# A change to a kernel

A Trainium2 kernel in raw Bass. Each change is traced through the code before it is run; then its result is given, and at the end why.

## The inputs

From the reference program:

~~~python
kernel_name = 'mk_adj_preln_d2_adj_r2_1cca96'
~~~

The reference program's inputs, by name, type and shape:

~~~text
x: float32 [32, 256, 256]
adj: int32 [32, 256, 256]
L0_gnn_W: float32 [256, 256]
L0_gnn_a: float32 [512, 1]
L1_gnn_W1: float32 [256, 512]
L1_gnn_att_src1: float32 [4, 128]
L1_gnn_att_dst1: float32 [4, 128]
L1_gnn_b1: float32 [512]
L1_gnn_W2: float32 [512, 256]
L1_gnn_att_src2: float32 [1, 256]
L1_gnn_att_dst2: float32 [1, 256]
L1_gnn_b2: float32 [256]
~~~

## The kernel

This version passes the check below. Parts that the changes do not touch are left out, as marked.

~~~python
from contextlib import ExitStack
import concourse.bass as bass
from concourse import mybir
ALU = mybir.AluOpType
ACT = mybir.ActivationFunctionType
F32 = mybir.dt.float32
BF16 = mybir.dt.bfloat16
I32 = mybir.dt.int32
P = 128
FAR = float(2 ** 53)
HUGE = 3.0e38
SLOPE = 0.2
EPS = 1e-5
class Graph:
    def __init__(self, pair, offset):
        self.pair, self.offset = pair, offset
        self.side = offset % 2
# ... lines 18 to 23 left out
    def count(self, each=1, part=None):
        part = each if part is None else part
        return self.pair * (2 * each) + (self.offset * each + part)
    def count_side(self, each=16):
        return self.pair * each + (self.offset // 2 + 1) * each
    def exists(self):
        return not isinstance(self.pair, int) or self.offset >= 0
def gat_kernel(nc, x, adj, W0, a0, W1, as1, ad1, b1, W2, as2, ad2, b2, out):
    G, NN, D = x.shape
    H, F = as1.shape
    T = NN // P
    KC = D // P
    assert T == 2 and KC == 2 and F == P and H * F == 512 and G % 2 == 0 and W2.shape[1] == D
# ... lines 37 to 39 left out
    with ExitStack() as ctx:
# ... lines 41 to 48 left out
        w0 = sb("w0", [P, KC, D + 2])
        w1 = sb("w1", [P, KC, H * F])
        w2 = sb("w2", [P, H, D + 2])
        a0_bc = sb("a0_bc", [P, 2, D])
        a1_bc = sb("a1_bc", [P, 2, H * F])
        a2_bc = sb("a2_bc", [P, 2, D])
        wa1 = sb("wa1", [P, KC, 2 * H])
        wa_prod = sb("wa_prod", [P, D])
        b1c = sb("b1c", [P, H])
        b1m1 = sb("b1m1", [P, H])
        b2_bc = sb("b2_bc", [P, D])
        ident = sb("ident", [P, P])
        ident_h = sb("ident_h", [P, P], BF16)
        no_self = sb("no_self", [P, T, NN], BF16)
        neg_half = sb("neg_half", [P, T])
        x_sb = two("x_sb", [P, T, D])
        adj_sb = two("adj_sb", [P, T, NN], I32)
        edges = two("edges", [P, T, NN], BF16)
# ... lines 67 to 71 left out
        h0 = two("h0", [P, T, D])
        h0T = two("h0T", [P, KC, NN])
        neg = two("neg", [P, T, NN], BF16)
        neg1 = two("neg1", [P, T, NN], BF16)
        cols0 = two("cols0", [P, T, 2])
        src0 = two("src0", [P, NN])
        s0 = two("s0", [P, T, NN])
        shift0 = two("shift0", [P, T])
        den0 = two("den0", [P, T])
        rden0 = two("rden0", [P, T])
        p0 = two("p0", [P, T, NN])
        wh = two("wh", [P, T, D])
        pos = two("pos", [P, T, D])
        x1a = two("x1a", [P, T, D])
        x1 = two("x1", [P, T, D])
        stats1 = two("stats1", [P, T, 6])
        mv1 = two("mv1", [P, T, 2])
        veps1 = two("veps1", [P, T])
        rstd1 = two("rstd1", [P, T])
        h1 = two("h1", [P, T, D])
        h1T = two("h1T", [P, KC, NN])
        x1b = two("x1b", [P, T, D])
        cols1 = two("cols1", [P, T, 2 * H])
        xl1 = two("xl1", [P, T, H * F])
        src1 = two("src1", [P, H, NN])
# ... lines 97 to 102 left out
        p1T = two("p1T", [P, H, T * NN])
# ... lines 104 to 106 left out
        xl2 = two("xl2", [P, T, D + 2])
        src2 = two("src2", [P, NN])
        s2 = two("s2", [P, T, NN])
        shift2 = two("shift2", [P, T])
        den2 = two("den2", [P, T])
        rden2 = two("rden2", [P, T])
        p2 = two("p2", [P, T, NN])
        p2T = two("p2T", [P, T * NN])
        y = two("y", [P, T, D])
        tr = [bank("tr0"), bank("tr1")]
        mm = [bank("mm0"), bank("mm1")]
        bc = [bank("bc0"), bank("bc1")]
        ps_w = bank("ps_w")
        ps_c = bank("ps_c")
        wh_bank = [ps_w, ps_c]
        c1_ps = ps_c[:, 512 - 2 * H * T:].rearrange("p (t c) -> p t c", t=T)
        w0_in, w1_in, w2_in = sem("w0_in"), sem("w1_in"), sem("w2_in")
        x_in = [sem("x_in0"), sem("x_in1")]
        adj_in = [sem("adj_in0"), sem("adj_in1")]
        out_done = [sem("out_done0"), sem("out_done1")]
        const_step, const_ready = sem("const_step"), sem("const_ready")
        wa_step, wa0_ready, wa_ready = sem("wa_step"), sem("wa0_ready"), sem("wa_ready")
        edges_ready, stats_step, mv_ready = sem("edges_ready"), sem("stats_step"), sem("mv_ready")
        ln_step, h0_ready = sem("ln_step"), sem("h0_ready")
        h0T_ps, h0T_ready, edgesT_ps, neg_ready = sem("h0T_ps"), sem("h0T_ready"), sem("edgesT_ps"), sem("neg_ready")
        cols0_ready, wh_ps, wh_ready = sem("cols0_ready"), sem("wh_ps"), sem("wh_ready")
        bc0_ps, src0_ready, lk0_done, s0_ready = sem("bc0_ps"), sem("src0_ready"), sem("lk0_done"), sem("s0_ready")
        p0_ready, rden0_ready, neg1_ready = sem("p0_ready"), sem("rden0_ready"), sem("neg1_ready")
        hp_ps, pos_ready, x1a_done, x1_ready = sem("hp_ps"), sem("pos_ready"), sem("x1a_done"), sem("x1_ready")
        stats1_step, mv1_ready, veps1_done, rstd1_ready, h1_ready = (
            sem("stats1_step"), sem("mv1_ready"), sem("veps1_done"), sem("rstd1_ready"), sem("h1_ready"))
        h1T_ps, h1T_ready, x1b_ready = sem("h1T_ps"), sem("h1T_ready"), sem("x1b_ready")
        c1_ps_ready, cols1_ready, xl1_ps, xl1_ready = sem("c1_ps_ready"), sem("cols1_ready"), sem("xl1_ps"), sem("xl1_ready")
        bc1_ps, src1_ready, lk1_done, s1_ready = sem("bc1_ps"), sem("src1_ready"), sem("lk1_done"), sem("s1_ready")
        e1_ready, rden1_ready, p1_ready = sem("e1_ready"), sem("rden1_ready"), sem("p1_ready")
        p1T_ps, p1T_ready, o1_ps, ex_ready, rl_done, h2T_ready = (
            sem("p1T_ps"), sem("p1T_ready"), sem("o1_ps"), sem("ex_ready"), sem("rl_done"), sem("h2T_ready"))
        xl2_ps, xl2_ready = sem("xl2_ps"), sem("xl2_ready")
        bc2_ps, src2_ready, lk2_done, s2_ready = sem("bc2_ps"), sem("src2_ready"), sem("lk2_done"), sem("s2_ready")
        p2_ready, rden2_ready, p2T_ps, p2T_ready = sem("p2_ready"), sem("rden2_ready"), sem("p2T_ps"), sem("p2T_ready")
        o2_ps, y_ready = sem("o2_ps"), sem("y_ready")
        def run(eng, body, between=lambda: None):
            def step(t, pair=0):
                def graph(k):
# ... lines 151 to 159 stand in the diff
                step(4, pair)
            for t in range(G - 3, G + 1):
                step(t)
        held_dve, held_pool = sem("held_dve"), sem("held_pool")
        def hold(eng, signal, value, held):
            eng.wait_ge(signal, value)
            eng.sem_inc(held, 1)
        block = ctx.enter_context(nc.Block())
        @block.sync
        def _(sp):
            def load(g, k):
                sp.dma_start(x_sb[k][:], xv[g]).then_inc(x_in[k], 16)
                sp.dma_start(adj_sb[k][:], adjv[g]).then_inc(adj_in[k], 16)
            load(0, 0)
            sp.dma_start(w0[:, :, 0:D], W0.rearrange("(c p) f -> p c f", p=P)).then_inc(w0_in, 16)
            sp.dma_start(a0_bc[:], a0.rearrange("(s f) o -> o s f", s=2).broadcast_to([P, 2, D])).then_inc(w0_in, 16)
            load(1, 1)
            sp.dma_start(w1[:], W1.rearrange("(c p) f -> p c f", p=P)).then_inc(w1_in, 16)
            sp.dma_start(a1_bc[:, 0, :], as1.rearrange("(o h) f -> o (h f)", o=1).broadcast_to([P, H * F])).then_inc(w1_in, 16)
            sp.dma_start(a1_bc[:, 1, :], ad1.rearrange("(o h) f -> o (h f)", o=1).broadcast_to([P, H * F])).then_inc(w1_in, 16)
            sp.dma_start(w2[:, :, 0:D], W2.rearrange("(h p) f -> p h f", p=P)).then_inc(w2_in, 16)
            sp.dma_start(a2_bc[:, 0, :], as2.broadcast_to([P, D])).then_inc(w2_in, 16)
            sp.dma_start(a2_bc[:, 1, :], ad2.broadcast_to([P, D])).then_inc(w2_in, 16)
            sp.dma_start(b1c[:], b1.rearrange("(h p) -> p h", p=P), allow_slow_non_contiguous=True).then_inc(w2_in, 16)
            sp.dma_start(b2_bc[:], b2.rearrange("(o f) -> o f", o=1).broadcast_to([P, D])).then_inc(w2_in, 16)
            def body(A, C, B, N):
                if C:
                    sp.wait_ge(y_ready, C.count(T))
                    sp.dma_start(outv[C.index()], y[C.side][:]).then_inc(out_done[C.side], 16)
                if B and N and (not isinstance(N.pair, int) or N.offset < G - 1):
                    nxt = B + 2
                    sp.wait_ge(x1a_done, B.count())
                    sp.wait_ge(edges_ready, B.count())
                    sp.dma_start(x_sb[B.side][:], xv[nxt.index()]).then_inc(x_in[B.side], 16)
                    sp.dma_start(adj_sb[B.side][:], adjv[nxt.index()]).then_inc(adj_in[B.side], 16)
            run(sp, body)
            sp.wait_ge(out_done[0], 16 * (G // 2))
            sp.wait_ge(out_done[1], 16 * (G // 2))
        @block.gpsimd
        def _(pool):
            k = 0
            for t_, v in ((ident, 0.0), (ident_h, 0.0), (no_self, 1.0), (neg_half, -0.5)):
                pool.memset(t_[:], v).then_inc(const_step, 1)
            pool.wait_ge(const_step, 4)
            for t_, v in [(ident[:], 1.0), (ident_h[:], 1.0)] + [(no_self[:, t, t * P:(t + 1) * P], 0.0) for t in range(T)]:
                pool.affine_select(out=t_, in_=t_, compare_op=ALU.not_equal, fill=v, base=0,
                                   pattern=[[-1, P]], channel_multiplier=1).then_inc(const_ready, 1)
            def body(A, C, B, N):
                def scale_p(h):
                    pool.wait_ge(rden1_ready, A.count(H, h + 1))
                    pool.tensor_tensor(p1[a][:, h], e1[a][:, h], rden1[a][:, h, :].unsqueeze(2).to_broadcast([P, T, NN]),
                                       ALU.mult).then_inc(p1_ready, 1)
                if N:
                    n = N.side
                    if (N - 2).exists():
                        pool.wait_ge(edgesT_ps, (N - 2).count())
                    hold(pool, adj_in[n], N.count_side(), held_pool)
                    pool.tensor_scalar(edges[n][:], adj_sb[n][:], 0.0, None, ALU.is_gt).then_inc(edges_ready, 1)
# ... lines 218 to 223 stand in the diff
                    pool.tensor_scalar(nmean[n][:], mv[n][:, :, 0], -1.0, None, ALU.mult).then_inc(ln_step, 1)
# ... lines 225 to 234 stand in the diff
                    hold(pool, ln_step, N.count(3), held_pool)
                    for t in range(T):
# ... lines 237 to 251 stand in the diff
                        pool.wait_ge(y_ready, (A - 2).count(T))
                    for t in range(T):
                        pool.tensor_tensor(x1b[a][:, t, :], x1[a][:, t, :], b2_bc[:], ALU.add).then_inc(x1b_ready, 1)
            run(pool, body)
        @block.scalar
        def _(act):
            def body(A, C, B, N):
                if A:
                    a = A.side
                if B:
# ... lines 262 to 275 stand in the diff
                    act.copy(xl1[a][:, t, :], mm[t][:]).then_inc(xl1_ready, 1)
                def xl2_out(t):
                    act.wait_ge(xl2_ps, C.count(T, t + 1))
# ... lines 279 to 355 stand in the diff
            def fold(w, width, w_bc, dst, parts, start):
                n = start
                for c in range(w.shape[1]):
                    for s in range(2):
                        for h in range(parts):
                            cut = slice(h * width, (h + 1) * width)
                            if n:
                                dve.wait_ge(wa_step, n)
                            dve.tensor_tensor_reduce(wa_prod[:, 0:width], w[:, c, cut], w_bc[:, s, cut],
                                                     (1.0, 1.0 - SLOPE)[s], 0.0, ALU.mult, ALU.add,
                                                     dst[:, c, s * parts + h:s * parts + h + 1]).then_inc(wa_step, 1)
                            n += 1
                return n
            dve.wait_ge(w0_in, 32)
            folded = fold(w0, D, a0_bc, w0[:, :, D:], 1, 0)
            def softmax_head(lk_done, s_ready, g, each, first, ps, src, col, s, shift, mask):
                for t in range(T):
                    dve.scalar_tensor_tensor(out=s[:, t, :], in0=ps, scalar=col(t), in1=src,
                                             op0=ALU.add, op1=ALU.max).then_inc(lk_done, 1)
                hold(dve, lk_done, g.count(each, first + T), held_dve)
                for t in range(T):
                    dve.tensor_tensor_reduce(s[:, t, :], s[:, t, :], mask[:, t, :], -1.0, HUGE, ALU.add, ALU.min,
                                             shift(t)).then_inc(s_ready, 1)
            def body(A, C, B, N):
                if A:
                    a = A.side
                if B:
                    b = B.side
                if C:
                    c = C.side
                def head(h):
                    if h % 2 == 0:
                        dve.wait_ge(src1_ready, A.count(2, h // 2 + 1))
                    softmax_head(lk1_done, s1_ready, A, H * T, T * h, bc[1][:, (h % 2) * NN:(h % 2 + 1) * NN],
                                 src1[a][:, h, :], lambda t: cols1[a][:, t, H + h:H + h + 1], s1[a][:, h],
                                 lambda t: shift1[a][:, h, t:t + 1], neg1[a])
                def head_rden(h):
                    dve.wait_ge(e1_ready, A.count(H * T, T * h + 2))
                    dve.reciprocal(rden1[a][:, h, :], den1[a][:, h, :]).then_inc(rden1_ready, 1)
                def elu(h):
                    dve.wait_ge(ex_ready, A.count(H, h + 1))
                    dve.tensor_scalar(rl[a][:, h, :], mm[h % 2][:, 0:NN], b1m1[:, h:h + 1], -1.0,
                                      ALU.add, ALU.max).then_inc(rl_done, 1)
# ... lines 399 to 407 stand in the diff
                    for t in range(T):
                        dve.bn_stats(stats[n][:, t, :], x_sb[n][:, t, :]).then_inc(stats_step, 1)
                    if (N - 2).exists():
                        dve.wait_ge(h0_ready, (N - 2).count(T))
                    hold(dve, stats_step, N.count(T), held_dve)
# ... lines 413 to 452 stand in the diff
                                             in1=x_sb[b][:].rearrange("p t f -> p (t f)"),
                                             op0=ALU.mult, op1=ALU.add).then_inc(x1a_done, 1)
                    dve.wait_ge(x1a_done, B.count())
                    if (B - 2).exists():
                        dve.wait_ge(x1b_ready, (B - 2).count(T))
                    for t in range(T):
                        dve.tensor_tensor(x1[b][:, t, :], x1a[b][:, t, :], pos[b][:, t, :], ALU.add).then_inc(x1_ready, 1)
                    for t in range(T):
                        dve.wait_ge(x1_ready, B.count(T, t + 1))
                        dve.bn_stats(stats1[b][:, t, :], x1[b][:, t, :]).then_inc(stats1_step, 1)
                    hold(dve, stats1_step, B.count(T), held_dve)
# ... lines 464 to 471 stand in the diff
                    for t in range(T):
# ... lines 473 to 479 stand in the diff
                    dve.wait_ge(o2_ps, C.count())
                    if (C - 2).exists():
                        dve.wait_ge(out_done[c], (C - 2).count_side())
                    for t in range(T):
# ... lines 484 to 491 stand in the diff
                n = fold(w1, F, a1_bc, wa1, H, n)
                dve.wait_ge(w2_in, 16 * 5)
                n = fold(w2, D, a2_bc, w2[:, :, D:], 1, n)
                dve.tensor_scalar(b1m1[:], b1c[:], -1.0, None, ALU.add).then_inc(wa_step, 1)
                dve.wait_ge(wa_step, n + 1)
            run(dve, body, late_setup)
        FOLD0 = KC * 2
        FOLD_ALL = FOLD0 + KC * 2 * H + H * 2
        @block.tensor
        def _(pe):
            def turn(dst, src, width=P, eye=None):
                return pe.transpose(dst, src, (ident if eye is None else eye)[:])
            pe.wait_ge(const_ready, 4)
            pe.wait_ge(wa_step, FOLD0)
            def body(A, C, B, N):
                if A:
                    a = A.side
                if C:
# ... lines 510 to 527 stand in the diff
                    pe.wait_ge(p1T_ready, A.count(H, h + 1))
                    if h == 0:
                        pe.wait_ge(xl1_ready, A.count(T))
                    elif h >= 2:
                        pe.wait_ge(h2T_ready, A.count(H, h - 1))
                    for st in range(T):
                        last = pe.matmul(mm[h % 2][:, 0:NN], xl1[a][:, st, h * F:(h + 1) * F],
                                         p1T[a][:, h, st * NN:(st + 1) * NN], start=(st == 0), stop=(st == T - 1))
                    last.then_inc(o1_ps, 1)
                def spread(dst, col):
# ... lines 538 to 550 stand in the diff
                    for cc in range(KC):
                        last = pe.matmul(mm[t][:], h1T[a][:, cc, t * P:(t + 1) * P], w1[:, cc, :],
                                         start=(cc == 0), stop=(cc == KC - 1))
                    last.then_inc(xl1_ps, 1)
                def xl2_tile(t):
                    for h in range(H):
# ... lines 557 to 637 stand in the diff
                        pe.wait_ge(lk0_done, B.count(T))
                    else:
# ... lines 640 to 678 stand in the diff
def kernel(**inputs):
    import numpy as _np
    import concourse.bacc as _bacc
    from concourse import mybir as _mybir
    from concourse.bass_utils import run_bass_kernel_spmd as _run
    nc = _bacc.Bacc("TRN2", target_bir_lowering=False, num_devices=1)
    arrays, args = {}, []
    for name in _INS:
        a = _np.ascontiguousarray(inputs[name])
        arrays[f"in_{name}_dram"] = a
        args.append(nc.dram_tensor(f"in_{name}_dram", a.shape, _mybir.dt.from_np(a.dtype), kind="ExternalInput").ap())
    out = nc.dram_tensor("out_0_dram", inputs['x'].shape, _mybir.dt.float32, kind="ExternalOutput").ap()
    gat_kernel(nc, *args, out)
    r = _run(nc, [arrays], core_ids=[0])
    return r.results[0]["out_0_dram"]
~~~

## The check

Each version is built for the chip and then run in the instruction-level simulator with its race detector on. The run must end, and the outputs must be finite and agree with the reference within bounds. A version can fail by a data race, a semaphore race, a deadlock, NaN or inf, wrong values, a read of memory that it has not written, or a refusal by the build. The simulator fills memory that was never written with NaN and refuses most reads of bytes that still belong to an earlier tile.

## Change 1, to the kernel above

~~~diff
--- before.py
+++ after.py
@@ -151,9 +151,8 @@
                     return Graph(pair, k) if 0 <= k < G else None
                 body(graph(t), graph(t - 1), graph(t + 1), graph(t + 2))
             step(-2)
-            step(-1)
             between()
-            for t in (0, 1, 2):
+            for t in (-1, 0, 1, 2):
                 step(t)
             with eng.Fori(0, (G - 6) // 2) as pair:
                 step(3, pair)
@@ -218,6 +217,7 @@
                 if A:
                     a = A.side
                     scale_p(0)
+                    scale_p(1)
                 if N:
                     hold(pool, mv_ready, N.count(T), held_pool)
                     pool.tensor_scalar(veps[n][:], mv[n][:, :, 1], EPS, None, ALU.add).then_inc(ln_step, 1)
@@ -225,10 +225,14 @@
                     pool.wait_ge(ln_step, N.count(3, 2))
                     pool.tensor_tensor(rstd[n][:], veps[n][:], neg_half[:], ALU.pow).then_inc(ln_step, 1)
                 if A:
-                    scale_p(1)
-                if A:
                     scale_p(2)
                     scale_p(3)
+                if B:
+                    b = B.side
+                    hold(pool, mv1_ready, B.count(T), held_pool)
+                    pool.tensor_scalar(veps1[b][:], mv1[b][:, :, 1], EPS, None, ALU.add).then_inc(veps1_done, 1)
+                    pool.wait_ge(veps1_done, B.count())
+                    pool.tensor_tensor(rstd1[b][:], veps1[b][:], neg_half[:], ALU.pow).then_inc(rstd1_ready, 1)
                 if N:
                     if (N - 2).exists():
                         pool.wait_ge(h0T_ps, (N - 2).count())
@@ -237,15 +241,10 @@
                         pool.tensor_scalar(h0[n][:, t, :], x_sb[n][:, t, :], nmean[n][:, t:t + 1], rstd[n][:, t:t + 1],
                                            ALU.add, ALU.mult).then_inc(h0_ready, 1)
                 if B:
-                    b = B.side
                     if C:
                         pool.wait_ge(s2_ready, C.count(T))
                     pool.wait_ge(neg_ready, B.count())
                     pool.tensor_tensor(neg1[b][:], neg[b][:], no_self[:], ALU.mult).then_inc(neg1_ready, 1)
-                    hold(pool, mv1_ready, B.count(T), held_pool)
-                    pool.tensor_scalar(veps1[b][:], mv1[b][:, :, 1], EPS, None, ALU.add).then_inc(veps1_done, 1)
-                    pool.wait_ge(veps1_done, B.count())
-                    pool.tensor_tensor(rstd1[b][:], veps1[b][:], neg_half[:], ALU.pow).then_inc(rstd1_ready, 1)
                 if A:
                     pool.wait_ge(w2_in, 16 * 5)
                     if (A - 2).exists():
@@ -262,14 +261,16 @@
                     b = B.side
                 if C:
                     c = C.side
+                if N:
+                    n = N.side
                 def exps(h):
                     for t in range(T):
                         act.wait_ge(s1_ready, A.count(H * T, T * h + t + 1))
                         act.activation(e1[a][:, h, t, :], s1[a][:, h, t, :], ACT.Exp, bias=shift1[a][:, h, t:t + 1],
                                        scale=-1.0, accum_out=den1[a][:, h, t:t + 1]).then_inc(e1_ready, 1)
-                def scaled_src(k):
-                    act.wait_ge(bc1_ps, A.count(2, k + 1))
-                    act.mul(src1[a][:, 2 * k:2 * k + 2, :].rearrange("p h n -> p (h n)"), bc[1][:],
+                def scaled_src(g, k):
+                    act.wait_ge(bc1_ps, g.count(2, k + 1))
+                    act.mul(src1[g.side][:, 2 * k:2 * k + 2, :].rearrange("p h n -> p (h n)"), bc[1][:],
                             SLOPE).then_inc(src1_ready, 1)
                 def xl1_out(t):
                     act.wait_ge(xl1_ps, A.count(T, t + 1))
@@ -279,77 +280,74 @@
                     act.copy(xl2[c][:, t, :], mm[t][:, 0:D + 2]).then_inc(xl2_ready, 1)
                 def head_T(h):
                     act.wait_ge(p1T_ps, A.count(H, h + 1))
-                    act.copy(p1T[a][:, h, :], tr[h == 1][:]).then_inc(p1T_ready, 1)
+                    act.copy(p1T[a][:, h, :], tr[h % 2][:]).then_inc(p1T_ready, 1)
                 def head_exp(h):
                     act.wait_ge(o1_ps, A.count(H, h + 1))
                     act.activation(ex[a][:, h, :], mm[h % 2][:, 0:NN], ACT.Exp, bias=b1c[:, h:h + 1]).then_inc(ex_ready, 1)
-                if A:
-                    act.wait_ge(h1T_ps, A.count())
-                    act.activation(h1T[a][:].rearrange("p c n -> p (c n)"), tr[0][:], ACT.Relu).then_inc(h1T_ready, 1)
-                if B:
-                    act.wait_ge(h0T_ps, B.count())
-                    act.activation(h0T[b][:].rearrange("p c n -> p (c n)"), tr[1][:], ACT.Relu).then_inc(h0T_ready, 1)
-                    if (B - 2).exists():
-                        act.wait_ge(neg1_ready, (B - 2).count())
-                    act.wait_ge(edgesT_ps, B.count())
-                    act.activation(neg[b][:].rearrange("p t n -> p (t n)"), tr[0][:].bitcast(BF16)[:, 0:T * NN],
-                                   ACT.Copy, bias=-FAR, scale=FAR).then_inc(neg_ready, 1)
-                if A:
-                    scaled_src(0)
-                    exps(0)
-                if C:
-                    xl2_out(0)
-                if B:
-                    act.wait_ge(bc0_ps, B.count())
-                    act.mul(src0[b][:], bc[0][:, 0:NN], SLOPE).then_inc(src0_ready, 1)
-                if A:
-                    exps(1)
-                if C:
-                    xl2_out(1)
-                if A:
-                    scaled_src(1)
                 if B:
                     for t in range(T):
                         act.wait_ge(s0_ready, B.count(T, t + 1))
                         act.activation(p0[b][:, t, :], s0[b][:, t, :], ACT.Exp, bias=shift0[b][:, t:t + 1], scale=-1.0,
                                        accum_out=den0[b][:, t:t + 1]).then_inc(p0_ready, 1)
-                if A:
-                    xl1_out(0)
-                    head_T(0)
+                if C:
+                    xl2_out(0)
+                if A:
+                    exps(0)
                 if B:
                     act.wait_ge(rden0_ready, B.count())
                     for t in range(T):
                         act.activation(wh[b][:, t, :], wh_bank[t][:, 0:D], ACT.Copy,
                                        scale=rden0[b][:, t:t + 1]).then_inc(wh_ready, 1)
-                if A:
-                    exps(2)
-                    xl1_out(1)
-                if C:
-                    act.wait_ge(bc2_ps, C.count())
-                    act.mul(src2[c][:], bc[0][:, 0:NN], SLOPE).then_inc(src2_ready, 1)
-                if A:
-                    head_T(1)
+                if C:
+                    xl2_out(1)
+                if A:
+                    exps(1)
+                    xl1_out(0)
+                    scaled_src(A, 1)
                 if B:
                     act.wait_ge(hp_ps, B.count())
                     act.activation(pos[b][:].rearrange("p t f -> p (t f)"), ps_w[:], ACT.Relu,
                                    scale=1.0 - SLOPE).then_inc(pos_ready, 1)
+                if A:
+                    head_T(0)
+                    exps(2)
+                    xl1_out(1)
+                    head_T(1)
+                    head_exp(0)
+                    exps(3)
+                    head_T(2)
+                if C:
+                    act.wait_ge(bc2_ps, C.count())
+                    act.mul(src2[c][:], bc[0][:, 0:NN], SLOPE).then_inc(src2_ready, 1)
+                if A:
+                    head_exp(1)
+                if B:
+                    act.wait_ge(h1T_ps, B.count())
+                    act.activation(h1T[b][:].rearrange("p c n -> p (c n)"), tr[0][:], ACT.Relu).then_inc(h1T_ready, 1)
+                if A:
+                    head_T(3)
+                    head_exp(2)
                 if C:
                     for t in range(T):
                         act.wait_ge(s2_ready, C.count(T, t + 1))
                         act.activation(p2[c][:, t, :], s2[c][:, t, :], ACT.Exp, bias=shift2[c][:, t:t + 1], scale=-1.0,
                                        accum_out=den2[c][:, t:t + 1]).then_inc(p2_ready, 1)
-                if A:
-                    head_exp(0)
-                    exps(3)
-                    head_T(2)
-                    head_exp(1)
-                if C:
                     act.wait_ge(p2T_ps, C.count())
                     act.copy(p2T[c][:], tr[1][:]).then_inc(p2T_ready, 1)
                 if A:
-                    head_exp(2)
-                    head_T(3)
                     head_exp(3)
+                if B:
+                    scaled_src(B, 0)
+                if N:
+                    act.wait_ge(h0T_ps, N.count())
+                    act.activation(h0T[n][:].rearrange("p c n -> p (c n)"), tr[0][:], ACT.Relu).then_inc(h0T_ready, 1)
+                    if (N - 2).exists():
+                        act.wait_ge(neg1_ready, (N - 2).count())
+                    act.wait_ge(edgesT_ps, N.count())
+                    act.activation(neg[n][:].rearrange("p t n -> p (t n)"), tr[1][:].bitcast(BF16)[:, 0:T * NN],
+                                   ACT.Copy, bias=-FAR, scale=FAR).then_inc(neg_ready, 1)
+                    act.wait_ge(bc0_ps, N.count())
+                    act.mul(src0[n][:], bc[0][:, 0:NN], SLOPE).then_inc(src0_ready, 1)
             run(act, body)
         @block.vector
         def _(dve):
@@ -399,9 +397,20 @@
                     dve.wait_ge(rl_done, A.count(H, h + 1))
                     dve.scalar_tensor_tensor(out=h2T[a][:, h, :], in0=ex[a][:, h, :], scalar=1.0, in1=rl[a][:, h, :],
                                              op0=ALU.min, op1=ALU.add).then_inc(h2T_ready, 1)
-                if A:
-                    dve.wait_ge(c1_ps_ready, A.count())
-                    dve.tensor_copy(cols1[a][:], c1_ps).then_inc(cols1_ready, 1)
+                if B:
+                    dve.wait_ge(src0_ready, B.count())
+                    dve.wait_ge(neg_ready, B.count())
+                    softmax_head(lk0_done, s0_ready, B, T, 0, bc[0][:, 0:NN], src0[b][:],
+                                 lambda t: cols0[b][:, t, 1:2], s0[b], lambda t: shift0[b][:, t:t + 1], neg[b])
+                if A:
+                    dve.wait_ge(neg1_ready, A.count())
+                    head(0)
+                if B:
+                    dve.wait_ge(p0_ready, B.count(T))
+                    dve.reciprocal(rden0[b][:], den0[b][:]).then_inc(rden0_ready, 1)
+                if A:
+                    head(1)
+                    head_rden(0)
                 if N:
                     n = N.side
                     dve.wait_ge(x_in[n], N.count_side())
@@ -413,40 +422,8 @@
                     for t in range(T):
                         dve.bn_aggr(mv[n][:, t, :], stats[n][:, t, :]).then_inc(mv_ready, 1)
                 if A:
-                    dve.wait_ge(cols1_ready, A.count())
-                    dve.wait_ge(neg1_ready, A.count())
-                    head(0)
-                if B:
-                    dve.wait_ge(wh_ps, B.count(T))
-                    for t in range(T):
-                        dve.tensor_copy(cols0[b][:, t, :], wh_bank[t][:, D:D + 2]).then_inc(cols0_ready, 1)
-                if A:
-                    head(1)
-                    head_rden(0)
-                if B:
-                    dve.wait_ge(src0_ready, B.count())
-                    dve.wait_ge(neg_ready, B.count())
-                    dve.wait_ge(cols0_ready, B.count(T))
-                    softmax_head(lk0_done, s0_ready, B, T, 0, bc[0][:, 0:NN], src0[b][:],
-                                 lambda t: cols0[b][:, t, 1:2], s0[b], lambda t: shift0[b][:, t:t + 1], neg[b])
-                if A:
                     head_rden(1)
                     head(2)
-                if B:
-                    dve.wait_ge(p0_ready, B.count(T))
-                    dve.reciprocal(rden0[b][:], den0[b][:]).then_inc(rden0_ready, 1)
-                if C:
-                    dve.wait_ge(src2_ready, C.count())
-                    softmax_head(lk2_done, s2_ready, C, T, 0, bc[0][:, 0:NN], src2[c][:],
-                                 lambda t: xl2[c][:, t, D + 1:D + 2], s2[c], lambda t: shift2[c][:, t:t + 1], neg1[c])
-                if A:
-                    head_rden(2)
-                    head(3)
-                if C:
-                    dve.wait_ge(p2_ready, C.count(T))
-                    dve.reciprocal(rden2[c][:], den2[c][:]).then_inc(rden2_ready, 1)
-                if A:
-                    head_rden(3)
                 if B:
                     dve.wait_ge(pos_ready, B.count())
                     dve.scalar_tensor_tensor(out=x1a[b][:].rearrange("p t f -> p (t f)"), in0=ps_w[:], scalar=SLOPE,
@@ -464,8 +441,9 @@
                     for t in range(T):
                         dve.bn_aggr(mv1[b][:, t, :], stats1[b][:, t, :]).then_inc(mv1_ready, 1)
                 if A:
+                    head_rden(2)
+                    head(3)
                     elu(0)
-                    elu(1)
                 if B:
                     dve.wait_ge(rstd1_ready, B.count())
                     dve.wait_ge(mv1_ready, B.count(T))
@@ -473,7 +451,22 @@
                         dve.tensor_scalar(h1[b][:, t, :], x1[b][:, t, :], mv1[b][:, t, 0:1], rstd1[b][:, t:t + 1],
                                           ALU.subtract, ALU.mult).then_inc(h1_ready, 1)
                 if A:
+                    head_rden(3)
+                if C:
+                    dve.wait_ge(src2_ready, C.count())
+                    softmax_head(lk2_done, s2_ready, C, T, 0, bc[0][:, 0:NN], src2[c][:],
+                                 lambda t: xl2[c][:, t, D + 1:D + 2], s2[c], lambda t: shift2[c][:, t:t + 1], neg1[c])
+                if A:
+                    elu(1)
+                if B:
+                    dve.wait_ge(c1_ps_ready, B.count())
+                    dve.tensor_copy(cols1[b][:], c1_ps).then_inc(cols1_ready, 1)
+                if C:
+                    dve.wait_ge(p2_ready, C.count(T))
+                    dve.reciprocal(rden2[c][:], den2[c][:]).then_inc(rden2_ready, 1)
+                if A:
                     elu(2)
+                    elu(3)
                 if C:
                     dve.wait_ge(rden2_ready, C.count())
                     dve.wait_ge(x1b_ready, C.count(T))
@@ -484,8 +477,10 @@
                         dve.scalar_tensor_tensor(out=y[c][:, t, :], in0=ps_c[:, t * D:(t + 1) * D],
                                                  scalar=rden2[c][:, t:t + 1], in1=x1b[c][:, t, :],
                                                  op0=ALU.mult, op1=ALU.add).then_inc(y_ready, 1)
-                if A:
-                    elu(3)
+                if N:
+                    dve.wait_ge(wh_ps, N.count(T))
+                    for t in range(T):
+                        dve.tensor_copy(cols0[n][:, t, :], wh_bank[t][:, D:D + 2]).then_inc(cols0_ready, 1)
             def late_setup():
                 n = folded
                 dve.wait_ge(w1_in, 48)
@@ -510,18 +505,19 @@
                     c = C.side
                 if B:
                     b = B.side
+                if N:
+                    n = N.side
                 def head_turn(h):
-                    to = tr[h == 1]
                     pe.wait_ge(p1_ready, A.count(H, h + 1))
-                    if h == 0 and B:
-                        pe.wait_ge(neg_ready, B.count())
-                    elif h == 1 and not B:
-                        pe.wait_ge(p2T_ready, (A - 2).count())
-                    elif h >= 2:
-                        pe.wait_ge(p1T_ready, A.count(H, (1, 3)[h - 2]))
+                    if h == 0:
+                        pe.wait_ge(*((h0T_ready, B.count()) if B else (h1T_ready, A.count())))
+                    elif h == 1:
+                        pe.wait_ge(*((neg_ready, B.count()) if B else (p2T_ready, (A - 2).count())))
+                    else:
+                        pe.wait_ge(p1T_ready, A.count(H, h - 1))
                     for st in range(T):
                         for t in range(T):
-                            last = turn(to[:, st * NN + t * P:st * NN + (t + 1) * P],
+                            last = turn(tr[h % 2][:, st * NN + t * P:st * NN + (t + 1) * P],
                                         p1[a][:, h, t, st * P:(st + 1) * P])
                     last.then_inc(p1T_ps, 1)
                 def head_out(h):
@@ -538,13 +534,14 @@
                     for t in range(T):
                         last = turn(dst[:, t * P:(t + 1) * P], col(t).to_broadcast([P, P]))
                     return last
-                def spread_heads(k):
+                def spread_heads(g, k):
                     for i in range(2):
-                        last = spread(bc[1][:, i * NN:(i + 1) * NN], lambda t: cols1[a][:, t, 2 * k + i:2 * k + i + 1])
+                        last = spread(bc[1][:, i * NN:(i + 1) * NN],
+                                      lambda t: cols1[g.side][:, t, 2 * k + i:2 * k + i + 1])
                     last.then_inc(bc1_ps, 1)
                 def wh_tile(t):
                     for cc in range(KC):
-                        last = pe.matmul(wh_bank[t][:, 0:D + 2], h0T[b][:, cc, t * P:(t + 1) * P], w0[:, cc, :],
+                        last = pe.matmul(wh_bank[t][:, 0:D + 2], h0T[n][:, cc, t * P:(t + 1) * P], w0[:, cc, :],
                                          start=(cc == 0), stop=(cc == KC - 1))
                     last.then_inc(wh_ps, 1)
                 def xl1_tile(t):
@@ -557,81 +554,32 @@
                         last = pe.matmul(mm[t][:, 0:D + 2], h2T[c][:, h, t * P:(t + 1) * P], w2[:, h, :],
                                          start=(h == 0), stop=(h == H - 1))
                     last.then_inc(xl2_ps, 1)
-                if A:
-                    pe.wait_ge(h1_ready, A.count(T))
-                    if (A - 1).exists():
-                        pe.wait_ge(p1T_ready, (A - 1).count(H))
-                    else:
-                        pe.wait_ge(neg_ready, A.count())
-                    for cc in range(KC):
-                        for t in range(T):
-                            last = turn(tr[0][:, cc * NN + t * P:cc * NN + (t + 1) * P], h1[a][:, t, cc * P:(cc + 1) * P])
-                    last.then_inc(h1T_ps, 1)
-                if B:
-                    pe.wait_ge(h0_ready, B.count(T))
-                    if (B - 3).exists():
-                        pe.wait_ge(p2T_ready, (B - 3).count())
-                    elif (B - 2).exists():
-                        pe.wait_ge(p1T_ready, (B - 2).count(H))
-                    elif (B - 1).exists():
-                        pe.wait_ge(h0T_ready, (B - 1).count())
-                    for cc in range(KC):
-                        for t in range(T):
-                            last = turn(tr[1][:, cc * NN + t * P:cc * NN + (t + 1) * P], h0[b][:, t, cc * P:(cc + 1) * P])
-                    last.then_inc(h0T_ps, 1)
-                if A:
-                    pe.wait_ge(h1T_ready, A.count())
-                    pe.wait_ge(wa_step, FOLD_ALL)
-                    if (A - 2).exists():
-                        pe.wait_ge(y_ready, (A - 2).count(T))
-                    else:
-                        pe.wait_ge(wh_ready, A.count(T))
-                    for t in range(T):
-                        for cc in range(KC):
-                            last = pe.matmul(c1_ps[:, t, :], h1T[a][:, cc, t * P:(t + 1) * P], wa1[:, cc, :],
-                                             start=(cc == 0), stop=(cc == KC - 1))
-                    last.then_inc(c1_ps_ready, 1)
-                if B:
-                    pe.wait_ge(edges_ready, B.count())
-                    trh = tr[0][:].bitcast(BF16)
-                    for jt in range(T):
-                        for it in range(T):
-                            last = turn(trh[:, jt * NN + it * P:jt * NN + (it + 1) * P],
-                                        edges[b][:, it, :].rearrange("p (q t) -> p t q", t=T)[:, jt, :], eye=ident_h)
-                    last.then_inc(edgesT_ps, 1)
-                    pe.wait_ge(h0T_ready, B.count())
-                    if (B - 1).exists():
-                        pe.wait_ge(x1a_done, (B - 1).count())
-                    wh_tile(0)
-                if A:
-                    pe.wait_ge(cols1_ready, A.count())
-                    if (A - 1).exists():
-                        pe.wait_ge(lk1_done, (A - 1).count(H * T))
-                    spread_heads(0)
-                if B:
-                    wh_tile(1)
                 if C:
                     pe.wait_ge(h2T_ready, C.count(H))
                     xl2_tile(0)
-                if B:
-                    pe.wait_ge(cols0_ready, B.count(T))
-                    if (B - 3).exists():
-                        pe.wait_ge(lk2_done, (B - 3).count(T))
-                    elif (B - 1).exists():
-                        pe.wait_ge(lk0_done, (B - 1).count(T))
-                    spread(bc[0], lambda t: cols0[b][:, t, 0:1]).then_inc(bc0_ps, 1)
-                if C:
                     xl2_tile(1)
                 if A:
-                    pe.wait_ge(lk1_done, A.count(H * T, 2 * T))
-                    spread_heads(1)
+                    pe.wait_ge(h1T_ready, A.count())
                     if C:
                         pe.wait_ge(xl2_ready, C.count(T, 1))
                     xl1_tile(0)
+                    pe.wait_ge(lk1_done, A.count(H * T, 2 * T))
+                    spread_heads(A, 1)
+                if B:
+                    pe.wait_ge(wh_ready, B.count(T))
+                    for it in range(T):
+                        for jt in range(T):
+                            last = pe.matmul(ps_w[:, it * D:(it + 1) * D], p0[b][:, jt, it * P:(it + 1) * P],
+                                             wh[b][:, jt, :], start=(jt == 0), stop=(jt == T - 1))
+                    last.then_inc(hp_ps, 1)
+                if A:
                     head_turn(0)
                     if C:
                         pe.wait_ge(xl2_ready, C.count(T))
                     xl1_tile(1)
+                    head_turn(1)
+                    head_out(0)
+                    head_turn(2)
                 if C:
                     pe.wait_ge(xl2_ready, C.count(T))
                     if B:
@@ -640,39 +588,87 @@
                         pe.wait_ge(lk2_done, (C - 1).count(T))
                     spread(bc[0], lambda t: xl2[c][:, t, D:D + 1]).then_inc(bc2_ps, 1)
                 if A:
-                    head_turn(1)
-                if B:
-                    pe.wait_ge(wh_ready, B.count(T))
-                    for it in range(T):
-                        for jt in range(T):
-                            last = pe.matmul(ps_w[:, it * D:(it + 1) * D], p0[b][:, jt, it * P:(it + 1) * P],
-                                             wh[b][:, jt, :], start=(jt == 0), stop=(jt == T - 1))
-                    last.then_inc(hp_ps, 1)
-                if A:
-                    head_out(0)
-                    head_turn(2)
                     head_out(1)
+                if B:
+                    pe.wait_ge(h1_ready, B.count(T))
+                    if A:
+                        pe.wait_ge(p1T_ready, A.count(H, 3))
+                    else:
+                        pe.wait_ge(h0T_ready, B.count())
+                    for cc in range(KC):
+                        for t in range(T):
+                            last = turn(tr[0][:, cc * NN + t * P:cc * NN + (t + 1) * P], h1[b][:, t, cc * P:(cc + 1) * P])
+                    last.then_inc(h1T_ps, 1)
+                if A:
+                    head_turn(3)
+                    head_out(2)
+                if B:
+                    pe.wait_ge(h1T_ready, B.count())
+                    pe.wait_ge(wa_step, FOLD_ALL)
+                    for t in range(T):
+                        for cc in range(KC):
+                            last = pe.matmul(c1_ps[:, t, :], h1T[b][:, cc, t * P:(t + 1) * P], wa1[:, cc, :],
+                                             start=(cc == 0), stop=(cc == KC - 1))
+                    last.then_inc(c1_ps_ready, 1)
                 if C:
                     pe.wait_ge(p2_ready, C.count(T))
-                    pe.wait_ge(p1T_ready, A.count(H, 2) if A else C.count(H))
+                    pe.wait_ge(*((p1T_ready, A.count(H)) if A else (p2T_ready, (C - 1).count())))
                     for st in range(T):
                         for t in range(T):
                             last = turn(tr[1][:, st * NN + t * P:st * NN + (t + 1) * P], p2[c][:, t, st * P:(st + 1) * P])
                     last.then_inc(p2T_ps, 1)
                 if A:
-                    head_out(2)
-                    head_turn(3)
+                    head_out(3)
+                if B:
+                    pe.wait_ge(cols1_ready, B.count())
+                    if A:
+                        pe.wait_ge(lk1_done, A.count(H * T))
+                    spread_heads(B, 0)
+                if N:
+                    pe.wait_ge(h0_ready, N.count(T))
+                    if B:
+                        pe.wait_ge(h1T_ready, B.count())
+                    for cc in range(KC):
+                        for t in range(T):
+                            last = turn(tr[0][:, cc * NN + t * P:cc * NN + (t + 1) * P], h0[n][:, t, cc * P:(cc + 1) * P])
+                    last.then_inc(h0T_ps, 1)
                 if C:
                     pe.wait_ge(p2T_ready, C.count())
-                    if not A:
-                        pe.wait_ge(y_ready, (C - 1).count(T))
+                    pe.wait_ge(*((cols1_ready, B.count()) if B else (y_ready, (C - 1).count(T))))
                     for t in range(T):
                         for st in range(T):
                             last = pe.matmul(ps_c[:, t * D:(t + 1) * D], p2T[c][:, st * NN + t * P:st * NN + (t + 1) * P],
                                              xl2[c][:, st, 0:D], start=(st == 0), stop=(st == T - 1))
                     last.then_inc(o2_ps, 1)
-                if A:
-                    head_out(3)
+                if N:
+                    pe.wait_ge(edges_ready, N.count())
+                    if C:
+                        pe.wait_ge(p2T_ready, C.count())
+                    elif A:
+                        pe.wait_ge(p1T_ready, A.count(H))
+                    elif B:
+                        pe.wait_ge(neg_ready, B.count())
+                    trh = tr[1][:].bitcast(BF16)
+                    for jt in range(T):
+                        for it in range(T):
+                            last = turn(trh[:, jt * NN + it * P:jt * NN + (it + 1) * P],
+                                        edges[n][:, it, :].rearrange("p (q t) -> p t q", t=T)[:, jt, :], eye=ident_h)
+                    last.then_inc(edgesT_ps, 1)
+                    pe.wait_ge(h0T_ready, N.count())
+                    if B:
+                        pe.wait_ge(x1a_done, B.count())
+                    wh_tile(0)
+                    if C:
+                        pe.wait_ge(y_ready, C.count(T))
+                    elif B:
+                        pe.wait_ge(cols1_ready, B.count())
+                    wh_tile(1)
+                    pe.wait_ge(cols0_ready, N.count(T))
+                    if C:
+                        pe.wait_ge(lk2_done, C.count(T))
+                    elif B:
+                        pe.wait_ge(lk0_done, B.count(T))
+                    spread(bc[0], lambda t: cols0[n][:, t, 0:1]).then_inc(bc0_ps, 1)
             run(pe, body)
 _INS = ['x', 'adj', 'L0_gnn_W', 'L0_gnn_a', 'L1_gnn_W1', 'L1_gnn_att_src1', 'L1_gnn_att_dst1', 'L1_gnn_b1',
         'L1_gnn_W2', 'L1_gnn_att_src2', 'L1_gnn_att_dst2', 'L1_gnn_b2']
~~~

### Trace

1. The hunks, in order.
 - `run`: `between()` moves from after `step(-1)` to after `step(-2)`; it calls DVE's `late_setup`.
 - Pool: `scale_p(1)` joins `scale_p(0)`. The `rstd1` block (`veps1`, `rstd1`, `mv1_ready`, `rstd1_ready`) moves to after `scale_p(2)`, `scale_p(3)` and ahead of `h0`.
 - ACT: `scaled_src` takes a graph; `head_T` reads `tr[h % 2]`; `h1T` moves to the B role, `h0T`, `neg` and `src0` to the N role; the body is reordered.
 - DVE: `cols1` moves to B and `cols0` to N; `softmax_head` for layer 0 comes first; the `rden`, `elu` and layer 2 pieces are reordered; the waits on `cols1_ready` and `cols0_ready` go.
 - PE: the matching role moves, with changed waits for `tr`, `bc`, `ps_w` and `ps_c`.

2. Roles. `body(graph(t), graph(t - 1), graph(t + 1), graph(t + 2))` maps to A, C, B, N. So t=-2 has N=0; t=-1 has B=0, N=1; t=0 has A=0, B=1, N=2; t=1 has A=1, C=0, B=2, N=3.

3. Does `late_setup` come early enough? PE waits `wa_step, FOLD_ALL` in the B part, first at t=-1, and DVE folds between t=-2 and t=-1. FOLD0 = 2·2 = 4. FOLD_ALL = 4 + 2·2·4 + 4·2 = 28 for H=4, which follows from `H * F == 512` and F=128. The folds emit 4 + 16 + 8 = 28 and `b1m1` one more. DVE at t=-2 waits only on N work, which needs `w0` and not `w1`. The move is consistent.

4. Are the removed DVE waits covered? `cols1[a]` is now read in `head(0)` one step after `tensor_copy(cols1[b][:], c1_ps)`. The Trainium skill states that a Vector read after a Vector write needs a semaphore, so an order must exist. `head(0)` waits `src1_ready`; ACT raises it after `bc1_ps`; PE raises that after `pe.wait_ge(cols1_ready, B.count())`. The chain reaches the write. For `cols0`, `src0_ready` follows `bc0_ps`, which follows `pe.wait_ge(cols0_ready, N.count(T))`. Both are ordered.

5. Trip t=-2, N=0. Pool makes `edges`, waits `mv_ready`, makes `rstd` and `h0`. PE turns `h0` into `tr[0]`, ACT makes `h0T`, PE turns `edges` into `tr[1]`, then both `wh_tile`s. DVE copies `cols0`, PE spreads into `bc[0]`, ACT makes `src0`. No engine waits on a later item of its own queue.

6. Trip t=-1, B=0, N=1.
 - DVE runs layer 0 softmax; ACT makes `p0`; DVE makes `rden0`; ACT makes `wh`; PE writes `ps_w` after `wh_ready`; ACT makes `pos`.
 - Does that PE write meet a reader of the old `wh_bank[0]` data? ACT's reads end before `wh_ready`, and DVE's `cols0` copy ended before the `cols0_ready` wait of t=-2.
 - DVE's bn_stats for N=1 precedes its wait on `pos_ready`, so Pool's `mv_ready` wait is met. With no A, Pool reaches `hold(pool, mv1_ready, ...)` and raises `rstd1_ready` to 1. DVE's wait for `rstd1_ready` at 1 is satisfied and `h1` follows.
 - PE turns `h1` into `tr[0]` after `h0T_ready`, and N=1 into `tr[0]` after `h1T_ready`. `edges` go to `tr[1]` after `neg_ready, B.count()`. `wh_tile(0)` waits `x1a_done`, `wh_tile(1)` waits `cols1_ready`, and the `bc[0]` spread waits `lk0_done`. This trip ends.

7. Trip t=0, the first with A: A=0, B=1, N=2, no C. The Pool queue reads: edges for N; `scale_p(0)`; `scale_p(1)`; `mv_ready` work for N; `scale_p(2)`; `scale_p(3)`; then `hold(pool, mv1_ready, B.count(T), held_pool)` and the instruction that raises `rstd1_ready`. Each `scale_p(h)` begins `pool.wait_ge(rden1_ready, A.count(H, h + 1))`. For A=0 the values are 1, 2, 3, 4.

8. The DVE queue at t=0: layer 0 softmax for B; `head(0)`; `rden0`; `head(1)`; `head_rden(0)`; stats for N; `head_rden(1)`; `head(2)`; `x1a`, `x1`, `mv1` for B; `head_rden(2)`; `head(3)`; `elu(0)`; `dve.wait_ge(rstd1_ready, B.count())`; `h1`; and only then `head_rden(3)`.

9. Can Pool pass `scale_p(3)` before DVE passes the `rstd1_ready` wait? `rden1_ready` is raised only in `head_rden`, once per head. Before DVE's `rstd1_ready` wait, heads 0, 1 and 2 have raised it to 3. `scale_p(3)` asks for 4. The fourth increment is `head_rden(3)`, behind that wait in DVE's stream.

10. Can DVE's wait be met otherwise? `B.count()` for graph 1 is 0·2 + (1·1 + 1) = 2. At t=-1 `rstd1_ready` reached 1 for graph 0. The second increment is Pool's `pool.tensor_tensor(rstd1[b][:], ...).then_inc(rstd1_ready, 1)`, which stands after `scale_p(3)` in Pool's stream. No other engine raises it. Each engine runs its own stream, and neither wait can be bypassed.

11. Do unseen lines alter this? The Pool hunks show `scale_p(2)`, `scale_p(3)` followed directly by the `rstd1` block, and the DVE hunk shows `head_rden(3)` just after the `h1` loop. The left-out lines are not between them. In the earlier order Pool also computed `rstd1` after `scale_p(3)`, but DVE then ran `head_rden(3)` before reaching `rstd1_ready`; moving it behind `h1` is what closes the loop.

12. Does DVE even arrive at its wait? `elu(0)` needs `ex_ready`, hence `o1_ps` from `head_out(0)`, which needs `p1T` of head 0 and both `xl1` copies. PE reaches it after `head_turn(1)`; ACT's `head_exp(0)` precedes `exps(3)`, so `exps(3)` is not needed. DVE arrives. Had it stuck earlier, the run would still not end.

13. Remaining places, briefly. PE's `head_out(0)` waits `xl1_ready` T before overwriting `mm[0]`; `spread_heads(B, 0)` waits `lk1_done` for all heads before overwriting `bc[1]`; o2 into `ps_c` waits `cols1_ready`. These are ordered, and the later ones lie past the stop.

14. Weighing. One fault stands, and it holds on every schedule: at t=0 Pool waits for `rden1_ready` ≥ 4 while DVE waits for `rstd1_ready` ≥ 2, each increment sitting behind the other engine's wait. Nothing in the traced trips -2 and -1 shows an earlier race. The forecast is a deadlock at the first step that has both A and B.

Verdict before the run: it deadlocks (chance of passing: 3 in 100).

### Result

The version deadlocked.

~~~text
DeadlockException: Deadlock detected!
simulate(): machine quiescent with 12 timeline(s) still parked — deadlock:
  Core 0: DVE waits for PL, PL waits for DVE.
  The program has branches, so an instruction said to be still to come may never run.
  Core 0: DVE is stuck at I-1328 (EventSemaphore, just before kernel.py:451): rstd1_ready (Sem140) is 1 and must be >= 2. PL I-219 (TensorTensor, kernel.py:235) would add 1, but comes 3 instructions after I-214, where PL is stuck; 6 more instructions would add to it.
  Core 0: PL is stuck at I-214 (TensorTensor, kernel.py:209): rden1_ready (Sem154) is 3 and must be >= 4. DVE I-1332 (Reciprocal, kernel.py:392) would add 1, but comes 3 instructions after I-1328, where DVE is stuck; 28 more instructions would add to it.
  Core 0: ACT is stuck at I-568 (Activation, kernel.py:326): h1T_ps (Sem142) is 1 and must be >
~~~

## Trying a fix

Steps 9 and 10 found this fault: I-214 is Pool's `scale_p(3)` wanting `rden1_ready` 4 at 3, I-1328 DVE's wait wanting `rstd1_ready` 2 at 1. ACT's line, cut off, only follows. Pool must raise `rstd1_ready` before `scale_p(3)`; that keeps DVE's new order.

~~~diff
--- before.py
+++ after.py
@@ -227,5 +227,4 @@
                 if A:
                     scale_p(2)
-                    scale_p(3)
                 if B:
                     b = B.side
@@ -234,4 +233,6 @@
                     pool.wait_ge(veps1_done, B.count())
                     pool.tensor_tensor(rstd1[b][:], veps1[b][:], neg_half[:], ALU.pow).then_inc(rstd1_ready, 1)
+                if A:
+                    scale_p(3)
                 if N:
                     if (N - 2).exists():
~~~

`scale_p(2)` needs three increments and the `rstd1` block needs `mv1_ready`; DVE supplies both before its wait. DVE then writes `h1` and runs `head_rden(3)`, which frees `scale_p(3)`. PE asks for `h1` before `head_turn(3)`, so that order agrees, and head order and counts stay. The risk is a race in the steps with C, hidden until now; the waits on `tr`, `mm`, `bc`, `ps_w` and `ps_c` appear to cover their reuse. Chance of passing: 86 in 100.

The patched version passed the check.

The pass confirms that the loop between Pool and DVE is gone and that no second fault shows in the check (no chip run was made). The patch cures the fault. Only `scale_p(3)` gives up its earlier place and now follows the `rstd1` block. "Pool must raise `rstd1_ready` before `scale_p(3)`" is too strong: `head_rden(3)` ahead of DVE's `rstd1_ready` wait would also break the loop.

## Why change 1 failed

Rule, from the code and the message: two in-order instruction streams deadlock when each one's wait needs an increment placed after the other's wait. Before the change, `head_rden(3)` stood ahead of DVE's `pos_ready` part and its `rstd1_ready` wait, which protected Pool's order. A chip would hang too (not run): the Trainium skill's page on debugging hangs lists unsatisfiable semaphore waits as a usual cause.

The trace in hindsight. The forecast of a deadlock was right. Steps 9 and 10 decided it, and both hold. The message settles step 12's question whether DVE arrives at its wait, and step 11's about unseen lines between the waits and their increments. Step 13 named no second fault; the patched version keeps the waits listed there and passes.

To carry over. When work is reordered on either of two engines that feed each other, list for each wait the increment that meets it and every wait ahead of that increment on its own stream, with counts for the first trip where the roles of both waits are active (here t=0, which has A and B but no C).
